# A change to a kernel

A Trainium2 kernel in raw Bass. Each change is traced through the code before it is run; then its result is given, and at the end why.

## The inputs

From the reference program:

~~~python
kernel_name = 'mk_macaron_d1_jaxref_r4_1d75a3'
_drawn_inputs = setup_inputs
def setup_inputs(seed: int=0):
    np.random.seed(seed)
    _w = jnp.asarray
    def _L0_attn_setup():
        import jax, jax.numpy as jnp
        import numpy as np
        EMB = 1024
        HEADS = 32
        SCALE = 4
        D = EMB // HEADS
        HKV = HEADS // SCALE
        B, S = (2, 512)
        key = jax.random.key(seed)
        ks = jax.random.split(key, 7)
        std = 0.02
        return {'x': jax.random.normal(ks[0], (B, S, EMB), jnp.float32), 'Wq': jax.random.normal(ks[1], (EMB, D, HEADS), jnp.float32) * std, 'bq': jnp.zeros((D, HEADS), jnp.float32), 'Wk': jax.random.normal(ks[2], (EMB, D, HKV), jnp.float32) * std, 'bk': jnp.zeros((D, HKV), jnp.float32), 'Wv': jax.random.normal(ks[3], (EMB, D, HKV), jnp.float32) * std, 'bv': jnp.zeros((D, HKV), jnp.float32)}
    _L0_attn_in = _L0_attn_setup()
    def _L0_ffn_setup():
        import jax, jax.numpy as jnp
        import numpy as np
        IN_F = 1024
        OUT_F = 1024
        N_CLUSTERS = 64
        THRESHOLD = 0.01
        TEMPERATURE = 0.1
        BATCH, SEQ = (4, 512)
        key = jax.random.key(seed)
        k1, k2, k3, k4, k5 = jax.random.split(key, 5)
        s = 1.0 / np.sqrt(IN_F)
        return {'input': jax.random.normal(k1, (BATCH, SEQ, IN_F), dtype=jnp.float32), 'weight': jax.random.normal(k2, (OUT_F, IN_F), dtype=jnp.float32) * s, 'bias': jax.random.uniform(k3, (OUT_F,), dtype=jnp.float32, minval=-s, maxval=s), 'centroids': jax.random.normal(k4, (N_CLUSTERS, IN_F), dtype=jnp.float32) * s, 'assignments': jax.random.randint(k5, (OUT_F,), 0, N_CLUSTERS, dtype=jnp.int32)}
    _L0_ffn_in = _L0_ffn_setup()
    _d = {'L0_attn_x': _L0_attn_in['x'], 'L0_attn_Wq': _L0_attn_in['Wq'], 'L0_attn_bq': _L0_attn_in['bq'], 'L0_attn_Wk': _L0_attn_in['Wk'], 'L0_attn_bk': _L0_attn_in['bk'], 'L0_attn_Wv': _L0_attn_in['Wv'], 'L0_attn_bv': _L0_attn_in['bv'], 'L0_ffn_weight': _L0_ffn_in['weight'], 'L0_ffn_bias': _L0_ffn_in['bias'], 'L0_ffn_centroids': _L0_ffn_in['centroids'], 'L0_ffn_assignments': _L0_ffn_in['assignments']}
    _x0 = _d['L0_attn_x']
    _d['L0_attn_x'] = jax.random.normal(jax.random.fold_in(jax.random.key(seed), 1), (4, 1024, 1024), dtype=_x0.dtype)
    del _x0
    return _d
def setup_inputs(seed=0):
    import zlib
    import numpy as np
    out = dict(_drawn_inputs(seed))
    spreads = {'L0_attn_bq': (0.0, 0.8), 'L0_attn_bk': (0.0, 0.8), 'L0_attn_bv': (0.0, 0.577)}
    factors = {'L0_ffn_bias': 4.42}
    for name, (base, spread) in spreads.items():
        noise = np.random.default_rng([zlib.crc32(name.encode()), seed]).standard_normal(out[name].shape)
        drawn = base * np.exp(spread * noise) if base else spread * noise
        out[name] = jnp.asarray(drawn.astype(out[name].dtype))
    for name, factor in factors.items():
        out[name] = (out[name] * factor).astype(out[name].dtype)
    return out
~~~

## The kernel

This version passes the check below. Parts that the changes do not touch are left out, as marked.

~~~python
import numpy as np
import concourse.bass as bass
from concourse import mybir
from contextlib import ExitStack
F32 = mybir.dt.float32
F32R = mybir.dt.float32r
BF16 = mybir.dt.bfloat16
I32 = mybir.dt.int32
ALU = mybir.AluOpType
ACT = mybir.ActivationFunctionType
AX = mybir.AxisListType
ds = bass.ds
P = 128
EMB = 1024
KB = EMB // P
# ... lines 16 to 20 left out
NCL = 64
# ... lines 22 to 26 left out
HALF = 512
GROUP = 4
def macaron_kernel(nc, x_in, Wq, bq, Wk, bk, Wv, bv, W, ffn_bias, centroids, assignments, out):
    x_d = x_in.rearrange("b (n p) e -> (b n) p e", p=P)
    out_d = out.rearrange("b (n p) e -> (b n) p e", p=P)
    NT = x_d.shape[0]
    x2_d = nc.dram_tensor("x2_scratch", (NT, P, EMB), F32, kind="Internal").ap()
# ... lines 34 to 36 left out
    with ctx:
        def sb(name, shape, dt=F32):
            return ctx.enter_context(nc.sbuf_tensor(name, shape, dt))
        def sem(name):
            return ctx.enter_context(nc.semaphore(name))
# ... lines 42 to 44 left out
        y_hi_pair, y_lo_pair = sb("y_hi", [P, KB, 2, P], F32R), sb("y_lo", [P, KB, 2, P], F32R)
        y_hi = [y_hi_pair[:, :, n, :] for n in range(2)]
        y_lo = [y_lo_pair[:, :, n, :] for n in range(2)]
        work = sb("work", [P, 10240])
        x_ring = work[:, 0:SLOTS * EMB].rearrange("p (s n) -> p s n", n=EMB)
        y_tok = [work[:, 5120:6144], work[:, 6144:7168]]
# ... lines 51 to 68 left out
        ffn_part = sb("ffn_part", [P, 2, HALF])
# ... lines 70 to 78 left out
        best = [sb(f"best{n}", [P, NCL]) for n in range(2)]
# ... lines 80 to 85 left out
        token_on = [sb(f"token_on{n}", [P, NT]) for n in range(2)]
# ... lines 87 to 91 left out
        prob_c = exp_c
# ... lines 93 to 98 left out
        ps_t = ctx.enter_context(nc.psum_tensor("ps_t", [P, KB, P], F32))
        ps_a = ctx.enter_context(nc.psum_tensor("ps_a", [P, 2 * HALF], F32))
        ps_b = ctx.enter_context(nc.psum_tensor("ps_b", [P, 2 * HALF], F32))
        ps_s = ctx.enter_context(nc.psum_tensor("ps_s", [P, 2 * HALF], F32))
        scan_ps = [ps_t[:, :, :], ps_s[:, :].rearrange("p (k n) -> p k n", n=P)]
        weight_ps = ps_b[:, :].rearrange("p (k n) -> p k n", n=P)
        pair_ps = ps_a[:, 0:2 * P]
        group_ps = ps_a[:, HALF:HALF + GROUP * NCL]
        scan_memory = ExitStack()
        scan_hi = [y_hi_pair, scan_memory.enter_context(nc.sbuf_tensor("scan_hi", [P, KB, 2, P], F32R))]
        scan_lo = [y_lo_pair, scan_memory.enter_context(nc.sbuf_tensor("scan_lo", [P, KB, 2, P], F32R))]
        proj_sum = scan_memory.enter_context(nc.sbuf_tensor("proj_sum", [P, PROJ], F32))[:, :]
        def slot(t):
            return x_ring[:, ds(t % SLOTS, 1), :].rearrange("p a n -> p (a n)")
        def wait(eng, semaphore, value):
            if not isinstance(value, int) or value > 0:
                eng.wait_ge(semaphore, value)
        held = sem("held")
        def wait_alone(eng, semaphore, value):
            eng.wait_ge(semaphore, value)
            eng.sem_inc(held, 1)
        def product(pe, acc, hi, lo, w_h, w_l, cols):
            for k in range(KB):
                pe.matmul(acc, hi[:, k, :], w_h[:, k, cols], start=(k == 0), stop=False)
                pe.matmul(acc, hi[:, k, :], w_l[:, k, cols], start=False, stop=False)
                last = pe.matmul(acc, lo[:, k, :], w_h[:, k, cols], start=False, stop=(k == KB - 1))
            return last
        def transposes(pe, src, dst=None):
            dst = ps_t if dst is None else dst
# ... lines 128 to 130 left out
        def clusters(pe, acc, hi, lo):
            for k in range(KB):
                pe.matmul(acc, hi[:, k, :], cen[:, k, :], start=(k == 0), stop=False)
                last = pe.matmul(acc[:, 0:NCL], lo[:, k, :], cen[:, k, 0:NCL], start=False, stop=(k == KB - 1))
            return last
        def layer_norm_stats(dve, x, n, step, t, var_ready, norm_ready, sets=1, between=lambda: None):
            dve.bn_stats(bn[n][:, 0, :], x[:, 0:HALF])
            dve.bn_stats(bn[n][:, 1, :], x[:, HALF:EMB]).then_inc(step, 1)
            between()
            wait(dve, norm_ready, t + 1 - sets)
# ... lines 141 to 144 left out
        def layer_norm_factors(pool, n, t, var_ready, step, norm_ready, used, saved, keep=None, sets=1):
            wait(pool, used, t + 1 - sets)
            if saved is not None:
                wait(pool, saved, t + 1 - sets)
# ... lines 149 to 152 left out
            pool.tensor_tensor(norm[n][:, 0:1], minus_mean[n][:, :], norm[n][:, 1:2], ALU.mult).then_inc(norm_ready, 1)
# ... lines 154 to 157 left out
        def saved_norm(n, t):
            pair = norms[n][:, ds(t, 1), :].rearrange("p a b -> p (a b)")
            return pair[:, 0:1], pair[:, 1:2]
        def normed(act, y, x, minus_mean_rstd, rstd):
            return act.activation(y, x, ACT.Identity, bias=minus_mean_rstd, scale=rstd)
        def cluster_max(dve, acc, step, t, acc_read, ready):
            dve.tensor_reduce(logit_c[:, :], acc.rearrange("p (s c) -> p c s", s=2), axis=AX.X,
                              op=ALU.add).then_inc(acc_read, 1)
# ... lines 166 to 172 left out
        def cluster_probs(dve, n, step, t):
            dve.reciprocal(exp_inv[:, :], exp_sum[:, :]).then_inc(step, 1)
            dve.wait_ge(step, 4 * t + 2)
            dve.tensor_scalar(prob_c[:, :], exp_c[:, :], exp_inv[:, :], None, ALU.mult).then_inc(step, 1)
            dve.wait_ge(step, 4 * t + 3)
            dve.reduce_max(prob_max[:, :], prob_c[:, :], AX.X).then_inc(step, 1)
            dve.tensor_tensor(best[n][:, :], best[n][:, :], prob_c[:, :], ALU.max)
            dve.wait_ge(step, 4 * t + 4)
            dve.tensor_scalar(token_on[n][:, ds(t, 1)], prob_max[:, :], THRESHOLD, None, ALU.is_gt)
        const_set, ident_set, cen_loaded = sem("const_set"), sem("ident_set"), sem("cen_loaded")
        cen_t, cen_hi, cen_lo = sem("cen_t"), sem("cen_hi"), sem("cen_lo")
        assign_loaded, assign_set, onehot_set, bias_loaded = (sem("assign_loaded"), sem("assign_set"),
                                                              sem("onehot_set"), sem("bias_loaded"))
        w_loaded, wt_done, wt_hi, wt_lo = sem("w_loaded"), sem("wt_done"), sem("wt_hi"), sem("wt_lo")
        raw_loaded, q_summed, kv_moved = sem("raw_loaded"), sem("q_summed"), sem("kv_moved")
        proj_hi_set, proj_lo_set = sem("proj_hi_set"), sem("proj_lo_set")
        s_x_loaded = [sem(f"s_x_loaded{n}") for n in range(2)]
        s_step, s_var, s_power, s_norm = sem("s_step"), sem("s_var"), sem("s_power"), sem("s_norm")
        s_saved = sem("s_saved")
        s_y, s_t, s_hi, s_lo = sem("s_y"), sem("s_t"), sem("s_hi"), sem("s_lo")
        s_c, s_pair, s_fold = sem("s_c"), sem("s_pair"), sem("s_fold")
        s_cstep, s_cmax, s_cexp = sem("s_cstep"), sem("s_cmax"), sem("s_cexp")
        HD = HKV * D
        def scan(eng, step, prepare, group=lambda g, part: None):
# ... lines 197 to 222 left out
        with nc.Block() as block:
            @block.sync
            def _(sp):
                def step(i, par, ok):
                    if ok(i + 4):
                        t, n = i + 4, par
                        if not isinstance(t, int) or t >= 4:
                            wait_alone(sp, s_x_loaded[n], (t - n) * 8)
                            sp.wait_ge(s_y, t - 3)
                        sp.dma_start(scan_slot(t), x_d[ds(t, 1)].rearrange("a p n -> (a p) n")
                                     ).then_inc(s_x_loaded[n], 16)
                def weights(k, srcs):
# ... lines 235 to 237 left out
                    wait(sp, raw_loaded, 48 * k)
                    for src, a, b in zip(srcs, (0, EMB, EMB + HD), (EMB, EMB + HD, EMB + 2 * HD)):
                        sp.dma_start(proj_raw[:, a:b], src).then_inc(raw_loaded, 16)
                def block(k):
# ... lines 242 to 272 left out
            def _(pool):
                pool.memset(ident[:, :], 0.0).then_inc(ident_set, 1)
                pool.memset(ones[:, :], 1.0)
                pool.memset(minus_half[:, :], -0.5)
                pool.memset(minus_one[:, :], -1.0)
                pool.iota(cluster_int[:, :], pattern=[[0, 1]], base=0, channel_multiplier=1).then_inc(const_set, 1)
                pool.wait_ge(ident_set, 1)
                pool.affine_select(out=ident[:, :], in_=ident[:, :], compare_op=ALU.not_equal, fill=1.0, base=0,
                                   pattern=[[-1, P]], channel_multiplier=1).then_inc(ident_set, 1)
                pool.wait_ge(const_set, 1)
                def step(i, par, ok, q, p, g):
                    if ok(i + 2):
                        layer_norm_factors(pool, par, i + 2, s_var, s_power, s_norm, s_y, s_saved, norms[0], 2)
                def prepare(k, part):
                    if part == 2:
                        pool.wait_ge(proj_hi_set, k + 1)
                        pool.tensor_tensor(proj_lo[:, ds(k, 1), :].rearrange("p a n -> p (a n)"), proj_sum,
                                           proj_hi[:, ds(k, 1), :].rearrange("p a n -> p (a n)").bitcast(F32),
                                           ALU.subtract).then_inc(proj_lo_set, 1)
                scan(pool, step, prepare)
            @block.scalar
            def _(act):
                act.wait_ge(cen_t, 1)
                act.copy(cen[:, :, 0:NCL], ps_t[:, :, 0:NCL]).then_inc(cen_hi, 1)
                act.wait_ge(onehot_set, 1)
                def step(i, par, ok, q, p, g):
                    if ok(i):
                        act.wait_ge(s_t, i + 1)
                        wait(act, s_c, p)
                        act.copy(scan_hi[q // 2][:, :, par, :], scan_ps[par]).then_inc(s_hi, 1)
                    if ok(i + 1):
                        t, n = i + 1, (par + 1) % 2
                        act.wait_ge(s_norm, t + 1)
                        wait(act, s_t, t - 1)
                        normed(act, y_tok[n], scan_slot(t), norm[n][:, 0:1], norm[n][:, 1:2]).then_inc(s_y, 1)
                    if par == 0 and ok(i - 2):
                        act.wait_ge(s_c, p + 1)
                        wait(act, s_fold, p)
                        act.copy(pair_sums, pair_ps).then_inc(s_pair, 1)
                def group(g, part):
                    if part == 1:
                        act.wait_ge(s_cmax, g + 1)
                        act.activation(group_exp, group_exp_in, ACT.Exp, scale=INV_TEMPERATURE).then_inc(s_cexp, 1)
                def move_kv(k, dst):
                    act.wait_ge(raw_loaded, 48 * k + 48)
                    for a, b in ((EMB, HD), (EMB + HD, 2 * HD)):
                        moved = act.copy(dst[:, b:b + HD].rearrange("p (g d) -> p d g", g=HKV),
                                         proj_raw[:, a:a + HD].rearrange("p (d g) -> p d g", g=HKV))
                    moved.then_inc(kv_moved, 1)
                def prepare(k, part):
                    if part == 0:
                        wait(act, proj_lo_set, k)
                        move_kv(k, proj_sum)
                    if part == 1:
                        act.wait_ge(q_summed, k + 1)
                        act.wait_ge(kv_moved, k + 1)
                        act.copy(proj_hi[:, ds(k, 1), :].rearrange("p a n -> p (a n)"),
                                 proj_sum).then_inc(proj_hi_set, 1)
                    if part == 2:
                        act.wait_ge(wt_done, k + 1)
                        act.copy(w_hi[:, :, ds(k * P, P)], weight_ps).then_inc(wt_hi, 1)
                scan(act, step, prepare, group)
                move_kv(KB, proj_bias)
            @block.vector
            def _(dve):
# ... lines 338 to 351 left out
                def step(i, par, ok, q, p, g):
                    def low_part():
                        if ok(i):
                            dve.wait_ge(s_hi, i + 1)
                            dve.tensor_tensor(scan_lo[q // 2][:, :, par, :], scan_ps[par],
                                              scan_hi[q // 2][:, :, par, :].bitcast(F32),
                                              ALU.subtract).then_inc(s_lo, 1)
                    if ok(i + 2):
                        t = i + 2
                        dve.wait_ge(s_x_loaded[par], (t - par) * 8 + 16)
                        layer_norm_stats(dve, scan_slot(t), par, s_step, t, s_var, s_norm, 2, low_part)
                    else:
                        low_part()
# ... lines 365 to 395 left out
                def prepare(k, part):
                    if part == 0:
                        wait(dve, proj_lo_set, k)
                        sum_q(k, proj_sum)
                    if part == 2:
                        dve.wait_ge(wt_hi, k + 1)
                        dve.tensor_tensor(w_lo[:, :, ds(k * P, P)], weight_ps,
                                          w_hi[:, :, ds(k * P, P)].bitcast(F32), ALU.subtract).then_inc(wt_lo, 1)
# ... lines 404 to 406 left out
            def _(pe):
                pe.wait_ge(ident_set, 2)
                pe.wait_ge(cen_loaded, 16)
                for k in range(KB):
                    last = pe.transpose(ps_t[:, k, 0:NCL], cen_raw[:, k * P:(k + 1) * P], ident[0:NCL, 0:NCL])
                last.then_inc(cen_t, 1)
                pe.wait_ge(cen_lo, 1)
                def step(i, par, ok, q, p, g):
                    if ok(i):
                        pe.wait_ge(s_y, i + 1)
                        wait(pe, s_lo, i - 1)
                        transposes(pe, y_tok[par], scan_ps[par]).then_inc(s_t, 1)
                    if par == 0 and ok(i - 2):
                        hi, lo = scan_hi[1 - q // 2], scan_lo[1 - q // 2]
                        def low(k):
                            pe.matmul(pair_ps[0:NCL, :], cen[:, k, 0:NCL], lo[:, k, :, :], start=False, stop=False)
                        pe.wait_ge(s_lo, i)
                        wait(pe, s_pair, p)
                        for k in range(KB):
                            if k == KB - 1:
                                low(k)
                            last = pe.matmul(pair_ps, cen[:, k, :], hi[:, k, :, :], start=(k == 0),
                                             stop=(k == KB - 1))
                            if k < KB - 1:
                                low(k)
                        last.then_inc(s_c, 1)
                    if par == 1 and ok(i - 3):
                        pe.wait_ge(s_pair, p + 1)
                        if q == 3:
                            wait(pe, s_cmax, g)
                        for n in range(2):
                            at = ((q + 1) % GROUP + n) * NCL
                            last = pe.matmul(group_ps[:, at:at + NCL], pair_sums[:, n * P:(n + 1) * P], fold,
                                             start=True, stop=True)
                        last.then_inc(s_fold, 1)
                def prepare(k, part):
                    if part == 1:
                        pe.wait_ge(w_loaded, 16 * k + 16)
                        wait(pe, wt_lo, k)
                        transposes(pe, w_raw, weight_ps).then_inc(wt_done, 1)
                scan(pe, step, prepare)
# ... lines 448 to 451 left out
        mask_half = work2[:, 2048:3072]
        bias_half = work2[:, 3072:4096]
        qkv_tok = work2[:, 4096:4864]
        v_head = work2[:, 4864:5120]
        cluster_on = mask_half[0:NCL, 0:P // 2].bitcast(BF16)
        m_hit, m_count, m_on = sem("m_hit"), sem("m_count"), sem("m_on")
        m_rows, m_mask, m_bias = sem("m_rows"), sem("m_mask"), sem("m_bias")
        def select_vector(dve, n, acc):
            dve.tensor_scalar(hit[:, :], best[n][:, :], THRESHOLD, None, ALU.is_gt).then_inc(m_hit, 1)
            dve.wait_ge(m_count, n + 1)
            dve.tensor_scalar(cluster_on, acc[0:NCL, 0:P], 1.0, 0.5, ALU.min, ALU.mult).then_inc(m_on, 1)
            dve.wait_ge(bias_loaded, 16 * n + 16)
            dve.wait_ge(m_mask, n + 1)
            dve.tensor_tensor(bias_half, bias_raw, mask_half, ALU.mult).then_inc(m_bias, 1)
            dve.wait_ge(m_bias, n + 1)
        def select_tensor(pe, n, acc):
            pe.wait_ge(m_hit, n + 1)
            pe.matmul(acc[0:NCL, 0:P], hit[:, :], ones[:, :], start=True, stop=True).then_inc(m_count, 1)
            pe.wait_ge(m_on, n + 1)
            for h in range(2):
                last = pe.matmul(acc[:, h * HALF:(h + 1) * HALF], cluster_on,
                                 onehot[:, h * HALF:(h + 1) * HALF], start=True, stop=True)
            last.then_inc(m_rows, 1)
        def select_scalar(act, n, acc):
            act.wait_ge(m_rows, n + 1)
            act.copy(mask_half, acc[:, :]).then_inc(m_mask, 1)
        x_loaded, x2_ready, x2_stored = sem("x_loaded"), sem("x2_ready"), sem("x2_stored")
        y1_ready, y2_ready, y3_ready = sem("y1_ready"), sem("y2_ready"), sem("y3_ready")
        t1_done, t2_done, t3_done = sem("t1_done"), sem("t2_done"), sem("t3_done")
        hi1, hi2, hi3 = sem("hi1"), sem("hi2"), sem("hi3")
        lo1, lo2, lo3 = sem("lo1"), sem("lo2"), sem("lo3")
        ffn_done, ffn_read, x1_step = sem("ffn_done"), sem("ffn_read"), sem("x1_step")
        ln2_step, var2, power2, norm2 = sem("ln2_step"), sem("var2"), sem("power2"), sem("norm2")
        saved3, zeroed = sem("saved3"), sem("zeroed")
        ln3_step, var3, power3, norm3 = sem("ln3_step"), sem("var3"), sem("power3"), sem("norm3")
        proj_done, proj_read, qk_stored, v_stored = (sem("proj_done"), sem("proj_read"), sem("qk_stored"),
                                                     sem("v_stored"))
        q_loaded, k_loaded, v_loaded = sem("q_loaded"), sem("k_loaded"), sem("v_loaded")
        q_diag_ready, v_diag_ready = sem("q_diag_ready"), sem("v_diag_ready")
        scores_done, scores_read, exp_ready = sem("scores_done"), sem("scores_read"), sem("exp_ready")
        soft_step, probs_ready, heads_done = sem("soft_step"), sem("probs_ready"), sem("heads_done")
        o_ready, o_stored, o_loaded = sem("o_ready"), sem("o_stored"), sem("o_loaded")
        c_done, c_step, c_read, c_max, c_exp = sem("c_done"), sem("c_step"), sem("c_read"), sem("c_max"), sem("c_exp")
        EARLY = 2
        f_x_loaded = [sem(f"f_x_loaded{n}") for n in range(2)]
        f_y, f_t, f_hi, f_lo = sem("f_y"), sem("f_t"), sem("f_hi"), sem("f_lo")
        f_ffn, f_read, f_step, f_out = sem("f_ffn"), sem("f_read"), sem("f_step"), sem("f_out")
        def f_slot(t):
            return slot(t + 2)
        def f_acc(t, par):
            if isinstance(t, int) and t < EARLY:
                return (ps_b, ps_s)[t]
# ... lines 504 to 509 stand in the diff
            with eng.Fori(4, NT - 2) as i:
                emit(i, lambda t: True)
            for i in range(NT - 2, NT + 3):
                emit(i, lambda t: 0 <= t < NT)
        def prob_block(r, j):
            return (j * R4 + r) * D
        with nc.Block() as block:
            @block.sync
            def _(sp):
                def load(t):
                    wait(sp, x_loaded, 16 * t)
                    sp.dma_start(slot(t), x_d[ds(t, 1)].rearrange("a p n -> (a p) n")).then_inc(x_loaded, 16)
                def store(t, a, b, stored):
                    sp.dma_start(qkv_d[ds(t, 1), a:b].rearrange("a s k e -> (a k) s e"),
                                 qkv_tok[:, a * D:b * D].rearrange("p (s e) -> p s e", e=D)).then_inc(stored, 16)
                def step(i, ok):
                    if ok(i - 3):
                        t = i - 3
                        sp.wait_ge(x2_ready, t + 1)
                        sp.dma_start(x2_d[ds(t, 1)].rearrange("a p n -> (a p) n"), slot(t)).then_inc(x2_stored, 16)
                    if ok(i + 2):
                        if ok(i - 3):
                            sp.wait_ge(x2_stored, 16 * (i - 2))
                            sp.wait_ge(y3_ready, i - 2)
                        load(i + 2)
                    if at(i, NT):
                        sp.wait_ge(x2_stored, 16 * (NT - 3))
# ... lines 537 to 542 stand in the diff
                        store(t, 0, 2 * HKV, qk_stored)
                        sp.wait_ge(qk_stored, 16 * t + 16)
                        q, k = (qkv_d[ds(t, 1), HKV * s:HKV * (s + 1)] for s in range(2))
                        by_row_block = "a g (t r j) e -> r (a g t) (j e)"
                        wait(sp, q_diag_ready, t)
                        sp.dma_start(q_head[:, :], q.rearrange(by_row_block, t=T4, r=R4)).then_inc(q_loaded, 16)
                        wait(sp, scores_done, t)
# ... lines 550 to 554 left out
                    if ok(i - 2):
                        t = i - 2
                        sp.wait_ge(o_stored, 16 * t + 16)
                        wait(sp, x2_ready, t)
                        sp.dma_start(o_tok[:, :].rearrange("p (g d) -> p g d", g=HKV),
                                     o_d[ds(t, 1)].rearrange("a g k d -> (a k) g d")).then_inc(o_loaded, 16)
                    if ok(i - 1):
                        t = i - 1
                        sp.wait_ge(v_stored, 16 * t + 16)
                        v = qkv_d[ds(t, 1), 2 * HKV:3 * HKV]
                        wait(sp, v_diag_ready, t)
                        sp.dma_start(v_head, v.rearrange("a g (n j) e -> (a n) g (j e)", j=J8)).then_inc(v_loaded, 16)
                load(0)
                sp.wait_ge(zeroed, 1)
                main(sp, step)
# ... lines 570 to 575 stand in the diff
                    if ok(i - 3):
                        layer_norm_factors(pool, 1, i - 3, var3, power3, norm3, y3_ready, saved3,
                                           norms[1])
                    if ok(i):
                        layer_norm_factors(pool, 0, i, var2, power2, norm2, y2_ready, None)
                pool.memset(v_diag, 0.0)
                pool.memset(k_diag, 0.0).then_inc(zeroed, 1)
                main(pool, step)
# ... lines 584 to 592 stand in the diff
                    act.copy(y_hi[1][:, :, :], ps_t[:, :, :]).then_inc(f_hi, 1)
                def step(i, ok):
                    if ok(i + 1):
                        t = i + 1
                        act.wait_ge(x_loaded, 16 * t + 16)
                        wait(act, t2_done, i)
                        normed(act, y_tok[0], slot(t), *saved_norm(0, t)).then_inc(y1_ready, 1)
                    if ok(i - 2):
                        t = i - 2
                        act.wait_ge(q_loaded, 16 * t + 16)
                        wait(act, scores_done, t)
                        for b in range(T4):
                            last = act.activation(q_diag.rearrange("p (j t d) -> p j t d", t=T4, d=D)[:, :, b, :],
# ... lines 606 to 611 stand in the diff
                        wait(act, t3_done, t)
                        normed(act, y_tok[1], slot(t), norm[1][:, 0:1], norm[1][:, 1:2]).then_inc(y3_ready, 1)
                        act.wait_ge(t3_done, t + 1)
                        act.copy(y_hi[0][:, :, :], ps_t[:, :, :]).then_inc(hi3, 1)
# ... lines 616 to 618 left out
                    if ok(i + 1):
                        act.wait_ge(t1_done, i + 2)
                        act.copy(y_hi[0][:, :, :], ps_t[:, :, :]).then_inc(hi1, 1)
                    if ok(i):
# ... lines 623 to 628 stand in the diff
                    if ok(i - 2):
                        act.wait_ge(heads_done, i - 1)
                        wait(act, o_stored, 16 * (i - 2))
                        act.copy(o_head[:, :], ps_s[:, 0:HKV * D]).then_inc(o_ready, 1)
                        act.wait_ge(o_ready, i - 1)
                        act.dma_start(o_d[ds(i - 2, 1)].rearrange("a g (t r j) d -> r (a g t) (j d)", t=T4, r=R4),
                                      o_head[:, :]).then_inc(o_stored, 16)
                    if ok(i):
# ... lines 637 to 650 stand in the diff
                    dve.wait_ge(hi_sem, t + 1)
                    dve.tensor_tensor(y_lo[n][:, :, :], ps_t[:, :, :], y_hi[n][:, :, :].bitcast(F32),
                                      ALU.subtract).then_inc(lo_sem, 1)
                def ffn_half(i, n):
                    h = 1 - n
                    cols = slice(h * HALF, (h + 1) * HALF)
                    dve.wait_ge(ffn_done, 2 * i + n + 1)
                    dve.scalar_tensor_tensor(ffn_part[:, n, :], ps_a[:, cols], token_on[0][:, ds(i, 1)],
                                             mask_half[:, cols], ALU.mult, ALU.mult).then_inc(ffn_read, 1)
                    dve.wait_ge(ffn_read, 2 * i + n + 1)
                    dve.tensor_tensor(slot(i)[:, cols], slot(i)[:, cols], ffn_part[:, n, :],
                                      ALU.add).then_inc(x1_step, 1)
                def add_bias(t, n, cols, stored):
                    wait(dve, stored, 16 * t)
                    dve.wait_ge(proj_done, 2 * t + n + 1)
                    dve.tensor_tensor(qkv_tok[:, cols], ps_b[:, cols], proj_bias[:, cols],
                                      ALU.add).then_inc(proj_read, 1)
                def step(i, ok):
                    if ok(i):
                        dve.wait_ge(x_loaded, 16 * i + 16)
                        dve.wait_ge(y1_ready, i + 1)
                        dve.scalar_tensor_tensor(slot(i), bias_half, token_on[0][:, ds(i, 1)], slot(i), ALU.mult,
                                                 ALU.add).then_inc(x1_step, 1)
                    if ok(i - 3):
# ... lines 675 to 680 left out
                        dve.tensor_tensor(x2_v, x2_v, o_v, ALU.add).then_inc(x2_ready, 1)
# ... lines 682 to 686 left out
                    if ok(i - 2):
                        t = i - 2
                        dve.wait_ge(v_loaded, 16 * t + 16)
                        wait(dve, heads_done, t)
# ... lines 691 to 697 left out
                    if ok(i - 2):
# ... lines 699 to 706 left out
                        dve.tensor_tensor(probs_v, scores_v, row_max[:, :].unsqueeze(2).to_broadcast(wide),
                                          ALU.subtract).then_inc(scores_read, 1)
# ... lines 709 to 715 left out
                    if ok(i - 2):
# ... lines 717 to 719 left out
                        dve.tensor_tensor(probs_v, probs_v, row_inv[:, :].unsqueeze(2).to_broadcast(wide),
                                          ALU.mult).then_inc(soft_step, 1)
                        dve.wait_ge(soft_step, 4 * t + 4)
                        wait(dve, heads_done, t)
# ... lines 724 to 726 left out
                    if ok(i - 3):
                        dve.wait_ge(c_done, i - 2)
                        cluster_max(dve, ps_a[:, 0:2 * NCL], c_step, i - 3, c_read, c_max)
                    if ok(i - 1):
                        add_bias(i - 1, 1, slice(HALF, PROJ), v_stored)
# ... lines 732 to 736 left out
                    for t in range(EARLY):
                        if at(i, NT + t):
                            low_part(1, f_hi, f_lo, t)
# ... lines 740 to 745 stand in the diff
                    pe.wait_ge(lo2, t + 1)
                    wait(pe, proj_read, 2 * t)
                    product(pe, ps_b[:, cols], y_hi[1], y_lo[1], proj_hi, proj_lo, cols).then_inc(proj_done, 1)
                def early_transposes(t):
                    pe.wait_ge(f_y, t + 1)
                    pe.wait_ge(lo3, NT - 2 + t)
                    transposes(pe, y_tok[0]).then_inc(f_t, 1)
                def early_ffn(t, h):
                    cols = slice(h * HALF, (h + 1) * HALF)
                    pe.wait_ge(f_lo, t + 1)
# ... lines 756 to 759 left out
                    product(pe, f_acc(t, t)[:, cols], y_hi[1], y_lo[1], w_hi, w_lo, cols).then_inc(f_ffn, 1)
                def step(i, ok):
                    if at(i, NT + 2):
                        early_ffn(1, 0)
                        early_ffn(1, 1)
                    if ok(i):
                        pe.wait_ge(lo1, i + 1)
                        wait(pe, ffn_read, 2 * i)
                        product(pe, ps_a[:, HALF:EMB], y_hi[0], y_lo[0], w_hi, w_lo,
                                slice(HALF, EMB)).then_inc(ffn_done, 1)
                        if ok(i - 4):
                            pe.wait_ge(c_read, i - 3)
                        product(pe, ps_a[:, 0:HALF], y_hi[0], y_lo[0], w_hi, w_lo,
                                slice(0, HALF)).then_inc(ffn_done, 1)
                    if ok(i - 2):
# ... lines 775 to 777 left out
                        wait(pe, o_ready, t)
# ... lines 779 to 783 left out
                    if at(i, NT + 1):
                        early_ffn(0, 0)
                    if ok(i - 3):
                        pe.wait_ge(y3_ready, i - 2)
                        pe.wait_ge(lo2, i if ok(i) else NT)
# ... lines 789 to 794 stand in the diff
                        pe.wait_ge(lo3, i - 2)
                        pe.wait_ge(ffn_read, 2 * i + 2 if ok(i) else 2 * NT)
                        clusters(pe, ps_a[:, 0:2 * NCL], y_hi[0], y_lo[0]).then_inc(c_done, 1)
                    if ok(i + 1):
# ... lines 799 to 801 left out
                        else:
                            wait(pe, lo2, i)
                        transposes(pe, y_tok[0]).then_inc(t1_done, 1)
                    if ok(i - 1):
                        projection(i - 1, slice(HALF, PROJ))
# ... lines 807 to 817 left out
                    if ok(i):
                        pe.wait_ge(y2_ready, i + 1)
                        if ok(i + 1):
                            pe.wait_ge(lo1, i + 2)
# ... lines 822 to 915 stand in the diff
                        for h in range(2):
# ... lines 917 to 924 stand in the diff
    import numpy as _np
    import concourse.bacc as _bacc
    from concourse import mybir as _mybir
# ... lines 928 to 939 left out
~~~

## The check

Each version is built for the chip and then run in the instruction-level simulator with its race detector on. The run must end, and the outputs must be finite and agree with the reference within bounds. A version can fail by a data race, a semaphore race, a deadlock, NaN or inf, wrong values, a read of memory that it has not written, or a refusal by the build. The simulator fills memory that was never written with NaN and refuses most reads of bytes that still belong to an earlier tile. The race detector takes semaphore waits and drains, with what follows from them, as order. Queue order serves between TensorE's matmuls and transposes, except in the row-tile case below; on another engine it does not order a compute instruction's write after an earlier compute instruction's read, whatever the distance. It also counts as data races, when nothing orders them, two engines on one PSUM bank and 32-partition quadrant, reads included; two matmuls from different row tiles of one tiling mode into one bank and quadrant; and two Pool instructions in which different Q7 cores both read or both write the same 16 partitions, the cores being counted from each operand's start partition. A wait on an engine's compute instruction covers its earlier compute instructions. Most reads of SBUF or PSUM bytes last written under another tensor's name are refused, padding included.

## Change 1, to the kernel above

~~~diff
--- before.py
+++ after.py
@@ -504,6 +504,18 @@
             return (ps_a, ps_b)[par]
         def at(i, n):
             return isinstance(i, int) and i == n
+        def finish(eng, emit):
+            def ok(t):
+                return 0 <= t < NT
+            def todo(t):
+                return EARLY <= t < NT
+            for i in (-2, -1, 0, 1):
+                emit(i, i % 2, ok, todo)
+            with eng.Fori(1, (NT - 2) // 2) as m:
+                for u in range(2):
+                    emit(m * 2 + u, u, lambda t: True, lambda t: True)
+            for i in (NT - 2, NT - 1):
+                emit(i, i % 2, ok, todo)
         def main(eng, emit):
             for i in range(-1, 4):
                 emit(i, lambda t: 0 <= t < NT)
@@ -537,6 +549,11 @@
                         sp.wait_ge(y3_ready, NT - 3)
                         for t in range(EARLY):
                             sp.dma_start(f_slot(t), x2_d[t]).then_inc(f_x_loaded[t], 16)
+                    if at(i, NT + 1):
+                        sp.wait_ge(x2_stored, 16 * (NT - 2))
+                        sp.wait_ge(y3_ready, NT - 2)
+                        sp.wait_ge(f_x_loaded[0], 16)
+                        sp.dma_start(f_slot(EARLY), x2_d[EARLY]).then_inc(f_x_loaded[0], 16)
                     if ok(i - 1):
                         t = i - 1
                         sp.wait_ge(proj_read, 2 * t + 1)
@@ -570,6 +587,29 @@
                 sp.wait_ge(probs_ready, NT)
                 sp.dma_start(bias_raw, ffn_bias.partition_broadcast(P)).then_inc(bias_loaded, 16)
                 sp.wait_ge(x2_stored, 16 * NT)
+                sp.wait_ge(y3_ready, NT)
+                def load(t, n):
+                    wait(sp, f_x_loaded[n], (t - n) * 8)
+                    sp.dma_start(f_slot(t), x2_d[ds(t, 1)].rearrange("a p n -> (a p) n")).then_inc(f_x_loaded[n], 16)
+                def finish_step(i, par, ok):
+                    if ok(i):
+                        wait_alone(sp, f_step, 3 * i + 3)
+                        wait(sp, f_out, 16 * i)
+                        sp.dma_start(out_d[ds(i, 1)].rearrange("a p n -> (a p) n"), f_slot(i)).then_inc(f_out, 16)
+                    if ok(i + 4) and not at(i, EARLY - 4):
+                        if ok(i - 1):
+                            sp.wait_ge(f_out, 16 * i)
+                        load(i + 4, par)
+                for i in (-2, -1):
+                    finish_step(i, i % 2, lambda t: 0 <= t < NT)
+                finish_step(0, 0, lambda t: 0 <= t < NT)
+                finish_step(1, 1, lambda t: 0 <= t < NT)
+                with sp.Fori(1, (NT - 4) // 2) as m:
+                    for u in range(2):
+                        finish_step(m * 2 + u, u, lambda t: True)
+                for i in range(NT - 4, NT):
+                    finish_step(i, i % 2, lambda t: 0 <= t < NT)
+                sp.wait_ge(f_out, 16 * NT)
             @block.gpsimd
             def _(pool):
                 def step(i, ok):
@@ -584,9 +624,11 @@
             @block.scalar
             def _(act):
                 def early_norm(t):
-                    act.wait_ge(f_x_loaded[t], 16)
+                    act.wait_ge(f_x_loaded[t % 2], 16 * (t // 2) + 16)
                     if t == 0:
                         act.wait_ge(t2_done, NT)
+                    else:
+                        act.wait_ge(f_t, t)
                     normed(act, y_tok[0], f_slot(t), *saved_norm(1, t)).then_inc(f_y, 1)
                 def early_high(t):
                     act.wait_ge(f_t, t + 1)
@@ -606,6 +648,8 @@
                                                   q_head[:, :].rearrange("p (j d) -> p j d", d=D), ACT.Identity,
                                                   scale=own_t[:, b:b + 1])
                         last.then_inc(q_diag_ready, 1)
+                    if at(i, NT + 1):
+                        early_norm(1)
                     if ok(i - 3):
                         t = i - 3
                         act.wait_ge(norm3, t + 1)
@@ -623,6 +667,12 @@
                         act.wait_ge(norm2, i + 1)
                         act.wait_ge(t1_done, i + 2 if ok(i + 1) else NT)
                         normed(act, y_tok[0], slot(i), norm[0][:, 0:1], norm[0][:, 1:2]).then_inc(y2_ready, 1)
+                    if at(i, NT):
+                        early_norm(0)
+                    if at(i, NT + 1):
+                        act.wait_ge(f_ffn, 2)
+                        early_high(1)
+                        early_norm(2)
                     if ok(i - 3):
                         act.wait_ge(c_max, i - 2)
                         cluster_exp(act).then_inc(c_exp, 1)
@@ -637,14 +687,23 @@
                         act.wait_ge(t2_done, i + 1)
                         act.copy(y_hi[1][:, :, :], ps_t[:, :, :]).then_inc(hi2, 1)
                     if at(i, NT):
-                        early_norm(0)
                         early_high(0)
-                        early_norm(1)
-                    if at(i, NT + 1):
-                        act.wait_ge(f_ffn, 2)
-                        early_high(1)
                 select_scalar(act, 0, ps_s)
                 main(act, step)
+                act.wait_ge(saved3, NT)
+                def finish_step(i, par, ok, todo):
+                    if todo(i + 1):
+                        n = (par + 1) % 2
+                        act.wait_ge(f_t, i + 2)
+                        act.copy(y_hi[n][:, :, :], ps_t[:, :, :]).then_inc(f_hi, 1)
+                    if at(i, EARLY - 1):
+                        select_scalar(act, 1, ps_a)
+                    if todo(i + 2) and not at(i, EARLY - 2):
+                        t = i + 2
+                        act.wait_ge(f_x_loaded[par], (t - par) * 8 + 16)
+                        wait(act, f_t, i + 1)
+                        normed(act, y_tok[par], f_slot(t), *saved_norm(1, t)).then_inc(f_y, 1)
+                finish(act, finish_step)
             @block.vector
             def _(dve):
                 def low_part(n, hi_sem, lo_sem, t):
@@ -740,6 +799,28 @@
                 select_vector(dve, 0, ps_s)
                 dve.wait_ge(zeroed, 1)
                 main(dve, step)
+                def finish_step(i, par, ok, todo):
+                    if todo(i + 1):
+                        n = (par + 1) % 2
+                        dve.wait_ge(f_hi, i + 2)
+                        dve.tensor_tensor(y_lo[n][:, :, :], ps_t[:, :, :], y_hi[n][:, :, :].bitcast(F32),
+                                          ALU.subtract).then_inc(f_lo, 1)
+                    if ok(i):
+                        dve.wait_ge(f_y, i + 1)
+                        acc = f_acc(i, par)
+                        on = token_on[1][:, ds(i, 1)]
+                        dve.scalar_tensor_tensor(f_slot(i), bias_half, on, f_slot(i), ALU.mult, ALU.add).then_inc(f_step, 1)
+                        dve.wait_ge(f_step, 3 * i + 1)
+                        for h in range(2):
+                            cols = slice(h * HALF, (h + 1) * HALF)
+                            dve.wait_ge(f_ffn, 2 * i + h + 1)
+                            dve.scalar_tensor_tensor(ffn_part[:, h, :], acc[:, cols], on, mask_half[:, cols],
+                                                     ALU.mult, ALU.mult).then_inc(f_read, 1)
+                            dve.wait_ge(f_read, 2 * i + h + 1)
+                            dve.tensor_tensor(f_slot(i)[:, cols], f_slot(i)[:, cols], ffn_part[:, h, :],
+                                              ALU.add).then_inc(f_step, 1)
+                select_vector(dve, 1, ps_a)
+                finish(dve, finish_step)
             @block.tensor
             def _(pe):
                 def projection(t, cols):
@@ -789,6 +870,7 @@
                         transposes(pe, y_tok[1]).then_inc(t3_done, 1)
                     if at(i, NT + 1):
                         early_ffn(0, 1)
+                        early_transposes(1)
                     if ok(i - 1):
                         projection(i - 1, slice(0, HALF))
                     if ok(i - 3):
@@ -822,94 +904,18 @@
                         else:
                             pe.wait_ge(lo3, i - 2)
                         transposes(pe, y_tok[0]).then_inc(t2_done, 1)
-                    for t in range(EARLY):
-                        if at(i, NT + t):
-                            early_transposes(t)
+                    if at(i, NT):
+                        early_transposes(0)
                 select_tensor(pe, 0, ps_s)
                 main(pe, step)
-        def finish(eng, emit):
-            def ok(t):
-                return 0 <= t < NT
-            def todo(t):
-                return EARLY <= t < NT
-            for i in (-2, -1, 0, 1):
-                emit(i, i % 2, ok, todo)
-            with eng.Fori(1, (NT - 2) // 2) as m:
-                for u in range(2):
-                    emit(m * 2 + u, u, lambda t: True, lambda t: True)
-            for i in (NT - 2, NT - 1):
-                emit(i, i % 2, ok, todo)
-        with nc.Block() as block:
-            @block.sync
-            def _(sp):
-                def load(t, n):
-                    wait(sp, f_x_loaded[n], (t - n) * 8)
-                    sp.dma_start(f_slot(t), x2_d[ds(t, 1)].rearrange("a p n -> (a p) n")).then_inc(f_x_loaded[n], 16)
-                def step(i, par, ok):
-                    if ok(i):
-                        wait_alone(sp, f_step, 3 * i + 3)
-                        wait(sp, f_out, 16 * i)
-                        sp.dma_start(out_d[ds(i, 1)].rearrange("a p n -> (a p) n"), f_slot(i)).then_inc(f_out, 16)
-                    if ok(i + 4):
-                        if ok(i - 1):
-                            sp.wait_ge(f_out, 16 * i)
-                        load(i + 4, par)
-                for i in (-2, -1):
-                    step(i, i % 2, lambda t: 0 <= t < NT)
-                step(0, 0, lambda t: 0 <= t < NT)
-                step(1, 1, lambda t: 0 <= t < NT)
-                with sp.Fori(1, (NT - 4) // 2) as m:
-                    for u in range(2):
-                        step(m * 2 + u, u, lambda t: True)
-                for i in range(NT - 4, NT):
-                    step(i, i % 2, lambda t: 0 <= t < NT)
-                sp.wait_ge(f_out, 16 * NT)
-            @block.vector
-            def _(dve):
-                def step(i, par, ok, todo):
-                    if todo(i + 1):
-                        n = (par + 1) % 2
-                        dve.wait_ge(f_hi, i + 2)
-                        dve.tensor_tensor(y_lo[n][:, :, :], ps_t[:, :, :], y_hi[n][:, :, :].bitcast(F32),
-                                          ALU.subtract).then_inc(f_lo, 1)
-                    if ok(i):
-                        dve.wait_ge(f_y, i + 1)
-                        acc = f_acc(i, par)
-                        on = token_on[1][:, ds(i, 1)]
-                        dve.scalar_tensor_tensor(f_slot(i), bias_half, on, f_slot(i), ALU.mult, ALU.add).then_inc(f_step, 1)
-                        dve.wait_ge(f_step, 3 * i + 1)
-                        for h in range(2):
-                            cols = slice(h * HALF, (h + 1) * HALF)
-                            dve.wait_ge(f_ffn, 2 * i + h + 1)
-                            dve.scalar_tensor_tensor(ffn_part[:, h, :], acc[:, cols], on, mask_half[:, cols],
-                                                     ALU.mult, ALU.mult).then_inc(f_read, 1)
-                            dve.wait_ge(f_read, 2 * i + h + 1)
-                            dve.tensor_tensor(f_slot(i)[:, cols], f_slot(i)[:, cols], ffn_part[:, h, :],
-                                              ALU.add).then_inc(f_step, 1)
-                select_vector(dve, 1, ps_a)
-                finish(dve, step)
-            @block.scalar
-            def _(act):
-                def step(i, par, ok, todo):
-                    if todo(i + 1):
-                        n = (par + 1) % 2
-                        act.wait_ge(f_t, i + 2)
-                        act.copy(y_hi[n][:, :, :], ps_t[:, :, :]).then_inc(f_hi, 1)
-                    if todo(i + 2):
-                        t = i + 2
-                        act.wait_ge(f_x_loaded[par], (t - par) * 8 + 16)
-                        wait(act, f_t, i + 1)
-                        normed(act, y_tok[par], f_slot(t), *saved_norm(1, t)).then_inc(f_y, 1)
-                select_scalar(act, 1, ps_a)
-                finish(act, step)
-            @block.tensor
-            def _(pe):
-                def step(i, par, ok, todo):
+                def finish_step(i, par, ok, todo):
                     if todo(i + 1):
                         n = (par + 1) % 2
                         pe.wait_ge(f_y, i + 2)
                         wait(pe, f_lo, i + 1)
                         transposes(pe, y_tok[n]).then_inc(f_t, 1)
+                    if at(i, EARLY - 1):
+                        select_tensor(pe, 1, ps_a)
                     if todo(i):
                         pe.wait_ge(f_lo, i + 1)
                         wait(pe, f_read, 2 * (i - 1))
@@ -917,8 +923,7 @@
                             cols = slice(h * HALF, (h + 1) * HALF)
                             product(pe, f_acc(i, par)[:, cols], y_hi[par], y_lo[par], w_hi, w_lo,
                                     cols).then_inc(f_ffn, 1)
-                select_tensor(pe, 1, ps_a)
-                finish(pe, step)
+                finish(pe, finish_step)
 _INS = ["L0_attn_x", "L0_attn_Wq", "L0_attn_bq", "L0_attn_Wk", "L0_attn_bk", "L0_attn_Wv", "L0_attn_bv",
         "L0_ffn_weight", "L0_ffn_bias", "L0_ffn_centroids", "L0_ffn_assignments"]
 def kernel(**inputs):
~~~

### Trace

1. Hunks in order; NT = 4*1024/128 = 32.
   - `finish` moves above `main`, its text unchanged.
   - Sync, i = 33: an early load of tile 2 into `f_slot(2)`, on `f_x_loaded[0]`.
   - Sync tail: the old third block's stores and loads follow `main`; the tile 2 load is skipped at i = -2.
   - Scalar: `early_norm` becomes general. Norm 1 moves to i = 33, norm 2 is added, and `finish_step` with `select_scalar(act, 1, ps_a)` comes after `main`.
   - Vector: `select_vector(dve, 1, ps_a)` and `finish` follow `main` directly.
   - Tensor: `early_transposes(1)` moves to i = 33; `select_tensor` moves to i = 1 of `finish`.
   - The second `nc.Block()` and its boundary go. With it goes the order that the boundary gave between `main` and the finish.

2. Sync slots. `work[:, 5120:...]` starts `y_tok`, and the old code's `load(i + 4)` after store i-1 fits a ring of five. Then `f_slot(2)` is slot 4, last held by tile 29. The lines `sp.wait_ge(x2_stored, 16 * (NT - 2))` and `sp.wait_ge(y3_ready, NT - 2)` cover stores and norms of tiles 0 to 29. Store 30 was issued just before the first wait, on the same semaphore. Could its part increments meet 480? The Trainium skill's DMA page warns that two DMAs sharing a semaphore can fill each other's count. The older wait `16 * (NT - 3)` stands behind store 29 in the same shape, and that version passes the check. A small doubt remains on it.

3. Later loads. At i = -1, tile 3 goes to slot 0 (tile 30); at i = 0, tile 4 goes to slot 1 (tile 31). Both stand behind `x2_stored, 16 * NT` and the new `y3_ready, NT`. Tile 4 waits for `f_x_loaded[0]` >= 32, which is loads 0 and 2. At i = 1, tile 5 goes to slot 2 behind `f_out` 16, the store of tile 0. The new `load(t, n)` rebinds a name that `step` uses, but `main(sp, step)` has already been traced by then.

4. Does the early chain stall? At i = 32: norm 0, `early_transposes(0)` (`f_t` 1), high and low part 0. At i = 33, Scalar norm 1 needs `f_t` 1, which is available. TensorE issues `early_ffn(0, 0)` and `(0, 1)`, so `f_ffn` reaches 2, then transposes tile 1 after `f_y` 2 and `lo3` 31. Scalar waits for `f_ffn` 2, then `f_t` 2, copies `y_hi[1]`, and norm 2 waits for `f_x_loaded[0]` 32 and `f_t` 2. Sync's load 2 needs only `y3_ready` 30, given at Scalar's i = 32. No cycle.

5. Finish, first trips. TensorE's i = 1 transposes `y_tok[0]` after `f_y` 3 and `f_lo` 2, then runs `select_tensor`, which needs `m_hit` 2. Vector gives `m_hit` at the start of `select_vector`, then waits for `m_count` 2. Scalar's i = 1 copies `y_hi[0]` at `f_t` 3 and then does the mask copy at `m_rows` 2. Vector proceeds at `m_mask` 2. Middle trip, i = 2: TensorE takes `f_lo` 3 and `f_read` 2 and writes ps_a; `f_lo` 3 comes from Vector after its `m_mask` 2 wait, so Scalar's read of ps_a is complete. The last trip, i = 31, has `todo(32)` false and only consumes tile 31. This order closes.

6. Shared buffers without the block boundary. `y_hi[0]` for tile 2 is written after Scalar waited for `c_max` 32, which follows `c_done` 32, the last cluster read. `y_tok[1]` for tile 3 follows `act.wait_ge(t3_done, t + 1)` at t = 31. `cluster_on` overwrites `mask_half`; the last Vector reads of it are in `ffn_half(31, n)`, each followed by `dve.wait_ge(ffn_read, 2 * i + n + 1)`. `bias_half` was read before that, so the same wait covers it. ps_a's cluster columns were read before `m_hit` on Vector, under `c_read`.

7. `select_vector(dve, 1, ps_a)` starts with `dve.tensor_scalar(hit[:, :], best[n][:, :], THRESHOLD, ...)`, a read of `best[1]`. Who wrote `best[1]` last? `cluster_probs` for tile 31 at i = 34, in this order:
   - `dve.reduce_max(prob_max...).then_inc(step, 1)`
   - `dve.tensor_tensor(best[n]..., ALU.max)`, with no increment
   - `dve.wait_ge(step, 4 * t + 4)`
   - `dve.tensor_scalar(token_on[n]...)`, with no increment

   The wait for 4*31+4 = 128 is met by `reduce_max`, issued before the `best` write, so it does not cover that write. Is there a later Vector wait on a later Vector increment before `hit`? After the clusters come the `at(i, NT + t)` lines for t = 0, 1, false at i = 34, and then `select_vector`. Lines 732 to 736, where the call to `cluster_probs` should stand, are left out; nothing printed shows a covering wait after it.

8. Does queue order save that pair? The Trainium skill's Vector page states that the pipeline drain does not make a same-engine read after a write safe and that a semaphore is needed; it measured one intervening operation as removing the staleness. Here `token_on` stands between, so values may well come out right on the chip. The check, however, takes only semaphore waits and drains as order for this engine. Inside `main`, `best[1]` of tile t is ordered with t+1 by later step waits; the last tile alone depended on the block's end. `best[0]` still has a block end before `select_vector(dve, 0, ps_s)`.

9. Is `token_on[1]` open as well? `finish` reads it only after `dve.wait_ge(m_bias, n + 1)`, met by Vector's own later instruction, which covers all earlier ones. That closes it, but the wait comes after the `hit` read and cannot help `best[1]`.

10. Remaining places. `hit` itself is rewritten after `m_count` 1, so TensorE's old read is done. `ps_b` for tile 3 waits for `f_read` 4, past tile 0's reads. `norms[1]` of tile 2 was saved long before by the pool's ordered chain, and `saved3, NT` is awaited before the rest. No new operand is illegal, and no allocation is added.

11. Weighing: the `best[1]` read in `select_vector(dve, 1, ps_a)` lost the boundary that ordered it after tile 31's maximum, and no printed wait replaces it. It exists on every schedule. The shared `x2_stored` count is a weaker doubt. The forecast is a data race on `best1`, with the risk to that forecast in an unseen wait or a checker lenient on Vector read after write.

Verdict before the run: it fails with a data race (chance of passing: 16 in 100).

### Result

The version failed with a data race.

~~~text
RaceCondition: Single-core race (core 0)
READ(best1) without proper synchronization with prior op WRITE(best1) which is DVE instruction #1445, but this READ is only synchronized with DVE instructions through #1444.
Prior Instruction I-2759 : DVE TensorTensor out=[dt.float32@best1_set:[[64, 128], [1, 64]]] in=[dt.float32@best1_set:[[64, 128], [1, 64]], dt.float32@exp_c_set:[[64, 128], [1, 64]]] op=AluOpType.max 
Current Instruction I-2762 : DVE TensorScalarPtr out=[dt.float32@logit_c_set:[[64, 128], [1, 64]]] in=[dt.float32@best1_set:[[64, 128], [1, 64]], 0.01] op0=AluOpType.is_gt reverse0=False op1=AluOpType.bypass reverse1=False apply_transpose=False is_tensor_scalar_addr=False is_scalar_tensor_tensor=False is_tensor_tensor_scan=False negate_second_output=False  update:S[m_hit]++1
~~~

## Trying a fix

Step 7 found this fault. WRITE(best1), DVE instruction #1445 (I-2759), is tile 31's maximum; READ(best1), I-2762 with `update:S[m_hit]++1`, is the first line of `select_vector(dve, 1, ps_a)`. Its order reaches only #1444. A counted instruction behind the maximum can supply the rest.

~~~diff
--- before.py
+++ after.py
@@ -179,5 +179,7 @@
             dve.tensor_tensor(best[n][:, :], best[n][:, :], prob_c[:, :], ALU.max)
             dve.wait_ge(step, 4 * t + 4)
-            dve.tensor_scalar(token_on[n][:, ds(t, 1)], prob_max[:, :], THRESHOLD, None, ALU.is_gt)
+            last = dve.tensor_scalar(token_on[n][:, ds(t, 1)], prob_max[:, :], THRESHOLD, None, ALU.is_gt)
+            if n == 1:
+                last.then_inc(best_set, 1)
         const_set, ident_set, cen_loaded = sem("const_set"), sem("ident_set"), sem("cen_loaded")
         cen_t, cen_hi, cen_lo = sem("cen_t"), sem("cen_hi"), sem("cen_lo")
@@ -190,4 +192,5 @@
         s_step, s_var, s_power, s_norm = sem("s_step"), sem("s_var"), sem("s_power"), sem("s_norm")
         s_saved = sem("s_saved")
+        best_set = sem("best_set")
         s_y, s_t, s_hi, s_lo = sem("s_y"), sem("s_t"), sem("s_hi"), sem("s_lo")
         s_c, s_pair, s_fold = sem("s_c"), sem("s_pair"), sem("s_fold")
@@ -820,4 +823,5 @@
                             dve.tensor_tensor(f_slot(i)[:, cols], f_slot(i)[:, cols], ffn_part[:, h, :],
                                               ALU.add).then_inc(f_step, 1)
+                dve.wait_ge(best_set, NT)
                 select_vector(dve, 1, ps_a)
                 finish(dve, finish_step)
~~~

The `token_on[1]` write stands behind the maximum, so the wait for its 32nd increment covers both, and also Vector's last reads of `ffn_part` and `logit_c`. The count rests on the likely call in the left-out lines, once per tile with n = 1; fewer calls would deadlock. One more semaphore is needed. The hidden risk is another order lost with the block boundary, mainly around the shared buffers; the printed waits seem to close those. Chance of passing: 82 in 100.

The patched version passed the check.

The run confirms that a counted Vector instruction behind the last maximum closes the race, and that `best_set` reaches 32; the patched version was not run on a chip. The patch cures the fault. That `cluster_probs` runs once per tile with n = 1 was inferred, since the calling lines are left out, and was marked likely. The `hit` read now also waits for the last `token_on[1]` write. The three hunks were tested only together.

## Why change 1 failed

The rule that decides the case is the check's: on Vector, queue order does not order a read after a write. A wait on a compute instruction covers the instruction whose increment meets it and that engine's earlier compute instructions, never a later one. Before the change, the end of the main block stood between the last maximum and the selection.

Harm on a chip is not run and unclear: the Trainium skill's Vector page calls such a read unsafe, yet measured one intervening Vector operation as removing the staleness.

The trace in hindsight. The forecast was right, and step 7 decided it by the true cause.

False words:
- Step 1: "The second `nc.Block()`". The removed block is the third, after the scan and main blocks.
- Step 1: "`early_transposes(1)` moves to i = 33". The old `at(i, NT + t)` loop already ran it at i = 33; the change only places it earlier in that step, behind `early_ffn(0, 1)`.
- Step 4: "Sync's load 2 needs only `y3_ready` 30". It also waits for `x2_stored` 480 and `f_x_loaded[0]` 16.

Step 7 rested on left-out lines for the place of `cluster_probs`; the message confirms that no covering wait stood there. Step 11's doubt about checker leniency is settled: the check objects. The `x2_stored` doubt of step 2 is settled for the simulator by the patched version passing, not for the chip.

To carry over. When a block boundary between two phases is removed, find the last write of each buffer carried across and check that a wait or drain that covers that write (for a compute write, also a wait on a later compute instruction of its engine) orders it before the first read. Check in the same way the last read before the first overwrite. Between two TensorE matmuls or transposes queue order serves, except across row tiles of one tiling mode in one bank and quadrant. On Vector, a wait met by an earlier instruction does not cover it.
